# Transformer block with adaptive modulation, attention and four-expert mixture MLP

A Trainium2 kernel in raw Bass, and a series of changes to it. Each change is traced through the code, then its result is given.

The kernel runs three parts in turn: `setup` normalises and modulates the input and forms the values, `attention` handles eight groups of four heads, and `experts` does the output projection, the gate and four experts. In the projections and the gate, matrix operands are split into high and low parts, and seven products per tile rebuild the precision. In `attention` each group takes sixteen steps, and `plan` tells the compute engines which maxima, projections, row turns and output turns belong to a step. Scores alternate between two PSUM tensors, maxima between two others, and projections, row transposes and output transposes share `misc`. Counting semaphores order all of it: a wait names the total that must have been reached by the previous user of a buffer.

## The inputs

The reference program's inputs, by name, type and shape:

~~~text
x: float32 [2, 1024, 288]
cond_1152: float32 [2, 288]
L0_cond_w_adaln: float32 [288, 1728]
L0_cond_b_adaln: float32 [1728]
L0_cond_w_qkv: float32 [288, 864]
L0_cond_b_qkv: float32 [864]
L0_cond_w_proj: float32 [288, 288]
L0_cond_b_proj: float32 [288]
L0_cond_w_gate: float32 [288, 4]
L0_cond_w1: float32 [4, 288, 1152]
L0_cond_b1: float32 [4, 1152]
L0_cond_w2: float32 [4, 1152, 288]
L0_cond_b2: float32 [4, 288]
~~~

## The kernel

This version passes the check below. Parts that the changes do not touch are left out, as marked.

~~~python
from contextlib import ExitStack
import concourse.bass as bass
from concourse import mybir
ALU = mybir.AluOpType
ACT = mybir.ActivationFunctionType
AX = mybir.AxisListType
F32 = mybir.dt.float32
F32R = mybir.dt.float32r
P = 128
B, N, C = 2, 1024, 288
T = B * N
NT = T // P
NH, HD = 16, 18
HP = 32
HA = HD + 1
GH = 4
NG = NH // GH
GG = B * NG
GC = GH * HD
HALF = N // 2
KT = N // P
QT = HALF // P
MOD = 6 * C
NE, H = 4, 1152
HT = H // P
CH = 512
NCH = T // CH
TCH = CH // P
REM = C - 2 * P
LN_EPS = 1e-6
SCALE = HD ** -0.5
SH_MSA, SC_MSA = 0, C
G_MSA, SH_MLP, SC_MLP, G_MLP = 0, C, 2 * C, 3 * C
PRODUCTS = [(0, 0, 0, 0), (0, 1, 0, 1), (0, 2, 0, 2), (0, 0, 1, 0), (0, 1, 1, 1), (1, 0, 0, 0), (1, 1, 0, 1)]
def f32(ap):
    return ap.bitcast(F32)
# ... lines 37 to 50 left out
LOADS = 5
def rounds(*stages, extra=None):
    for r in range(NT + max(d for d, _ in stages)):
        for d, stage in stages:
            if 0 <= r - d < NT:
                stage(r - d)
        if extra:
            extra(r)
def build_kernel(nc, x, cond, w_adaln, b_adaln, w_qkv, b_qkv, w_proj, b_proj, w_gate, w1, b1, w2, b2, out):
    outer = ExitStack()
    def sb(stack, name, shape, dt=F32):
        return stack.enter_context(nc.sbuf_tensor(name, shape, dt))
    def pb(stack, name, shape, dt=F32):
        return stack.enter_context(nc.psum_tensor(name, shape, dt))
    def sem(stack, name):
        return stack.enter_context(nc.semaphore(name))
    o_dram = nc.dram_tensor("o_scratch", (GG, 2, P, QT * GC), F32, kind="Internal").ap()
# ... lines 68 to 98 left out
def split_group_weights(eng, wqk, g):
    wqk_raw, wqk_hi, wqk_lo, _, w_ld, w_split, _ = wqk
    eng.wait_ge(w_ld, 16 * 6 * (g + 1))
    hi = wqk_hi[:, :, :, :, 0:HD].rearrange("p k a h d -> p (k a) h d")
    lo = wqk_lo[:, :, :, :, 0:HD].rearrange("p k a h d -> p (k a) h d")
    raw = wqk_raw[:].rearrange("p k a (h d) -> p (k a) h d", d=HD)
    eng.tensor_copy(hi, raw).then_inc(w_split, 1)
    eng.wait_ge(w_split, 4 * g + 1)
    eng.tensor_tensor(lo, raw[:, 0:4], f32(hi[:, 0:4]), ALU.subtract).then_inc(w_split, 1)
    for i, q in enumerate((1, 3)):
        r = slice(q * HP, q * HP + REM)
        eng.wait_ge(w_split, 4 * g + 2 + i)
        eng.tensor_tensor(hi[r, 4:6], raw[r, 4:6], f32(hi[r, 4:6]), ALU.subtract).then_inc(w_split, 1)
    eng.wait_ge(w_split, 4 * g + 4)
def setup(nc, sb, pb, sem, xt, cond, w_adaln, b_adaln, w_qkv, b_qkv, x_hi, x_lo, mod_late, ident, half_neg, v_aug,
          wqk):
    ctx = ExitStack()
    KC, KN = 96, 3
    wqk_raw, wqk_hi, wqk_lo, bqk, w_ld, _, bias_ld = wqk
    with ctx:
# ... lines 119 to 168 left out
        MOD_BLOCKS = [(b, j) for b in range(B) for j in (1, 0)] + [(b, j) for b in range(B) for j in range(2, 6)]
        EARLY = 2 * C
        block = ctx.enter_context(nc.Block())
        @block.sync
        def _(sp):
            for b in range(B):
                sp.dma_start(cond_t[:, :, b], cond[b].rearrange("(k p) -> p k", p=KC)).then_inc(cond_ld, 16)
            for part, cols in enumerate((slice(0, EARLY), slice(EARLY, MOD))):
                sp.dma_start(wa[0:KC, :, cols], w_adaln[:, cols].rearrange("(k p) n -> p k n", p=KC))\
                  .then_inc(wa_ld[part], 16)
                sp.dma_start(wa[KC:KC + 1, KN - 1, cols], b_adaln[cols].rearrange("(a n) -> a n", a=1))\
                  .then_inc(wa_ld[part], 16)
                if part == 0:
                    for i in range(0, NT, 4):
                        sp.dma_start(x_in[:, i:i + 4], xt[:, i:i + 4]).then_inc(x_ld[i // 4], 16)
            load_group_weights(sp, w_qkv, wqk_raw, w_ld, 0)
            sp.wait_ge(bias_zero, 2)
            for h in range(GH):
                for a in range(2):
                    for b in range(B):
                        sp.dma_start(bqk[h * HP:h * HP + HD, b * NG:(b + 1) * NG, a],
                                     b_qkv[a * C:(a + 1) * C].rearrange("(g h d) -> h d g", h=GH, d=HD)[h])\
                          .then_inc(bias_ld, 16)
        @block.gpsimd
        def _(pool):
            nc.gpsimd.memset(ident[:], 0.0).then_inc(const_ok, 1)
            nc.gpsimd.memset(half_neg[:], -0.5).then_inc(const_ok, 1)
            pool.wait_ge(const_ok, 2)
            nc.gpsimd.affine_select(out=ident[:], in_=ident[:], compare_op=ALU.not_equal, fill=1.0, base=0,
                                    pattern=[[-1, P]], channel_multiplier=1).then_inc(const_ok, 1)
            pool.wait_ge(wv_ld, 16 * LOADS)
            split_weights(pool, wv_hi[:], wv_lo[:], wv_raw[:], (wv_ok, 0))
            nc.gpsimd.memset(bqk[:, :, 0], 0.0).then_inc(bias_zero, 1)
            nc.gpsimd.memset(bqk[:, :, 1], 1.0).then_inc(bias_zero, 1)
            nc.gpsimd.memset(f32(wqk_hi[:]), 0.0).then_inc(bias_zero, 1)
            nc.gpsimd.memset(f32(wqk_lo[:]), 0.0).then_inc(bias_zero, 1)
            for b in range(B):
                s = slice(b * KT, (b + 1) * KT)
                pool.wait_ge(veps_ok, b + 1)
                nc.gpsimd.tensor_tensor(rstd[:, s], veps[:, s], half_neg[:, s], ALU.pow).then_inc(rstd_ok, 1)
            def add_shift(t):
                pool.wait_ge(xm_ok, t + 1)
                if t >= 4:
                    pool.wait_ge(t_ok, t - 3)
                nc.gpsimd.tensor_tensor(h[:, t % 4, 0:C], xm[:, t % 2], mod_early[:, t // KT, SH_MSA:SH_MSA + C],
                                        ALU.add).then_inc(h_ok, 1)
            rounds((2, add_shift))
            pool.wait_ge(bias_zero, 4)
            split_group_weights(pool, wqk, 0)
        @block.scalar
        def _(act):
            load_rows(act, wv_raw, w_qkv[:, 2 * C:3 * C], wv_ld)
            act.dma_start(bv[:], b_qkv[2 * C:3 * C].rearrange("(a n) -> a n", a=1).broadcast_to([P, C]))\
               .then_inc(bv_ld, 16)
            act.wait_ge(cond_ld, 32)
            nc.scalar.activation(sig[:], cond_t[:], ACT.Exp, scale=-1.0).then_inc(exp_ok, 1)
            def normalise(t):
                act.wait_ge(shift_ok, 2 * (t // KT) + 2)
                if t >= 2:
                    act.wait_ge(xm_ok, t - 1)
                nc.scalar.activation(xn[:, t % 2], x_in[:, t], ACT.Identity, scale=rstd[:, t:t + 1],
                                     bias=shift[:, t:t + 1]).then_inc(xn_ok, 1)
            def remainder(t):
                act.wait_ge(h_ok, t + 1)
                rem = h[:, t % 4, 2 * P:C].unsqueeze(1).broadcast_to([P, 3, REM])
                nc.scalar.copy(h[:, t % 4, C:3 * P].rearrange("p (q c) -> p q c", q=3), rem).then_inc(rem_ok, 1)
            def high_part(t):
                act.wait_ge(t_ok, t + 1)
                nc.scalar.copy(x_hi[:, :, t * P:(t + 1) * P], t_ps[t % 3][:]).then_inc(hi_ok, 1)
            rounds((5, high_part), (3, remainder), (0, normalise))
        @block.vector
        def _(dve):
# ... lines 241 to 268 left out
            def modulation(i):
                b, j = MOD_BLOCKS[i]
                dve.wait_ge(mod_mm, i + 1)
                dst = mod_early[:, b, j * C:(j + 1) * C] if j < 2 else mod_late[:, b, (j - 2) * C:(j - 1) * C]
                nc.vector.tensor_scalar(dst, mod_ps[i % 3][:, 0:C], 1.0 if j in (1, 4) else 0.0, None, ALU.add)\
                  .then_inc(mod_ok, 1)
            moments(0)
# ... lines 276 to 294 left out
            def values(t):
                dve.wait_ge(v_mm, t + 1)
                nc.vector.tensor_tensor(v_aug[:, t, :, 0:HD], v_ps[t % 2][:, 0:C].rearrange("p (h d) -> p h d", d=HD),
                                        bv[:].rearrange("p (h d) -> p h d", d=HD), ALU.add).then_inc(v_ok, 1)
            def late_modulation(r):
                if 2 * B + r < len(MOD_BLOCKS):
                    modulation(2 * B + r)
            rounds((8, values), (6, low_parts), (1, scale), extra=late_modulation)
        @block.tensor
        def _(pe):
            def modulation(i):
                b, j = MOD_BLOCKS[i]
                if i in (0, 2 * B):
                    pe.wait_ge(wa_ld[i // (2 * B)], 32)
                if i >= 3:
                    pe.wait_ge(mod_ok, i - 2)
                for k in range(KN):
                    rows = slice(0, KC + (k == KN - 1))
                    mm = nc.tensor.matmul(mod_ps[i % 3][:, 0:C], silu_b[rows, k, b], wa[rows, k, j * C:(j + 1) * C],
                                          start=(k == 0), stop=(k == KN - 1))
                mm.then_inc(mod_mm, 1)
            pe.wait_ge(silu_ok, KN + 1)
            for i in range(2 * B):
                modulation(i)
            pe.wait_ge(const_ok, 3)
            pe.wait_ge(wv_ok, 4)
            def transposes(t):
                pe.wait_ge(rem_ok, t + 1)
                if t >= 3:
                    pe.wait_ge(lo_ok, t - 2)
                for k in range(3):
                    mm = nc.tensor.transpose(t_ps[t % 3][:, k], h[:, t % 4, k * P:(k + 1) * P], ident[:])
                mm.then_inc(t_ok, 1)
            def values(t):
                pe.wait_ge(lo_ok, t + 1)
                if t >= 2:
                    pe.wait_ge(v_ok, t - 1)
                for i, (xs, xk, ws, wk) in enumerate(PRODUCTS):
                    mm = nc.tensor.matmul(v_ps[t % 2][:, 0:C], (x_hi, x_lo)[xs][:, xk, t * P:(t + 1) * P],
                                          (wv_hi, wv_lo)[ws][:, wk], start=(i == 0), stop=(i == 6))
                mm.then_inc(v_mm, 1)
            def late_modulation(r):
                if 2 * B + r < len(MOD_BLOCKS):
                    modulation(2 * B + r)
            rounds((7, values), (4, transposes), extra=late_modulation)
STEPS = 2 * KT
MAXIMA = GH * QT
def plan(g):
    tiles, proj, rows, outs = ([[] for _ in range(STEPS)] for _ in range(4))
    def spread(group, first_tile, first_step, counts):
        for st, n in enumerate(counts, first_step):
            tiles[st] += [(group, first_tile + i) for i in range(n)]
            first_tile += n
    if g == 0:
        spread(0, MAXIMA, 0, (3, 3, 3, 3, 2, 2))
        spread(1, 0, 7, (4, 4, 4, 4, 4, 3, 3, 3, 3))
        rows[5], rows[11], outs[12] = [(0, 1)], [(1, 0)], [(0, 0)]
        for u, st in enumerate((0, 1, 2, 3)):
            proj[st] = [(1, u)]
        for u, st in enumerate((9, 10, 13, 14)):
            proj[st] = [(2, u)]
    else:
        outs[2], outs[10], rows[1] = [(g - 1, 1)], [(g, 0)], [(g, 1)]
        if g + 1 < GG:
            spread(g + 1, 0, 2, (3, 3, 2, 3, 2, 3, 2, 2, 2, 2, 2, 2, 2, 2))
            rows[9] = [(g + 1, 0)]
        if g + 2 < GG:
            for u, st in enumerate((4, 6, 8, 11)):
                proj[st] = [(g + 2, u)]
    return tiles, proj, rows, outs
def attention(nc, sb, pb, sem, w_qkv, x_hi, x_lo, ident, v_aug, wqk, o_dram):
    ctx = ExitStack()
    with ctx:
        wqk_raw, wqk_hi, wqk_lo, bqk, w_ld, w_split, bias_ld = wqk
        proj_f = sb(ctx, "proj_f", [P, 2, HALF])
        parts = sb(ctx, "parts", [P, 4, 2, HALF], F32R)
        Q_LO, Q_HI, K_HI, K_LO = range(4)
        rows_dram = nc.dram_tensor("rows_scratch", (GG, 2, 2, GH * QT, P), F32, kind="Internal").ap()
        stack = [sb(ctx, f"stack{i}", [3 * HP, GH, 2, 2, HALF], F32R) for i in range(2)]
        negmax = sb(ctx, "negmax", [P, 2, 2, GH * QT])
        rows_hi = sb(ctx, "rows_hi", [GH * QT, 2, P], F32R)
        rows_lo = sb(ctx, "rows_lo", [GH * QT, 2, P], F32R)
        probs = sb(ctx, "probs", [P, 2, GH, HALF])
        o_sb = sb(ctx, "o_sb", [P, 2, HALF])
        rsum = sb(ctx, "rsum", [P, 2, QT * GH])
        o_norm = sb(ctx, "o_norm", [P, 2, QT * GH, HD])
        s_ps = [pb(ctx, f"s_ps{i}", [P, HALF]) for i in range(2)]
        m_ps = [pb(ctx, f"m_ps{i}", [P, N]) for i in range(2)]
        o_ps = pb(ctx, "o_ps", [P, HALF])
        misc = pb(ctx, "misc", [P, HALF])
        zero_ok = sem(ctx, "zero_ok")
        proj_mm = sem(ctx, "proj_mm")
        proj_ok = sem(ctx, "proj_ok")
        parts_ok = sem(ctx, "parts_ok")
# ... lines 389 to 403 left out
        block = ctx.enter_context(nc.Block())
        def low_part(eng, g, u):
            n = 4 * g + u
            half, a = u // 2, u % 2
            eng.wait_ge(proj_ok, n + 1)
            eng.tensor_tensor(parts[:, (Q_LO, K_LO)[a], half], proj_f[:, u % 2], f32(parts[:, (Q_HI, K_HI)[a], half]),
                              ALU.subtract).then_inc(parts_ok, 1)
        def max_tile(m):
            return m // MAXIMA, (m // QT) % GH, m % QT
        @block.sync
        def _(sp):
            def load_w(g):
                if g < GG:
                    sp.wait_ge(w_split, 4 * g)
                    load_group_weights(sp, w_qkv, wqk_raw, w_ld, g)
            def load_stack(g):
                s = g % 2
                sp.wait_ge(parts_ok, 4 * (g + 1))
                if g >= 2:
                    sp.wait_ge(score_mm, 64 * (g - 1))
                n = HP if g < 2 else HA
                for h in range(GH):
                    for q, kinds in enumerate((slice(Q_HI, K_HI + 1), slice(Q_HI, K_LO + 1, 2), slice(Q_LO, K_HI + 1, 2))):
                        sp.dma_start(f32(stack[s][q * HP:q * HP + n, h]).rearrange("p a b n -> p a (b n)"),
                                     f32(parts[h * HP:h * HP + n, kinds]).rearrange("p a b n -> p a (b n)"))\
                          .then_inc(stack_ld[h], 16)
            def load_rows_of_max(g, half):
                n, s = 2 * g + half, g % 2
                sp.wait_ge(rows_step, 2 * (n + 1))
                for part, rows in enumerate((rows_hi, rows_lo)):
                    sp.dma_start(rows_dram[g, half, part], f32(rows[:, half])).then_inc(rows_st[half], 16)
                sp.wait_ge(rows_st[half], 32 * (g + 1))
                for part, q in enumerate((0, 2)):
                    sp.dma_start(f32(stack[s][q * HP + HD:q * HP + HA, :, 0, half]),
                                 rows_dram[g, half, part].rearrange("(a h t) n -> a h (t n)", a=1, h=GH))\
                      .then_inc(rows_ld[half], 16)
            def store(g, half):
                n = 2 * g + half
                sp.wait_ge(out_ok, n + 1)
                sp.dma_start(o_dram[g, half], o_norm[:, half].rearrange("p t d -> p (t d)")).then_inc(out_st[half], 16)
            load_w(1)
            load_stack(0)
            load_rows_of_max(0, 0)
            for g in range(GG):
                if g + 1 < GG:
                    load_stack(g + 1)
                if g == 0:
                    load_rows_of_max(0, 1)
                    load_w(2)
                else:
                    load_rows_of_max(g, 1)
                    store(g - 1, 1)
                if g + 1 < GG:
                    load_rows_of_max(g + 1, 0)
                store(g, 0)
                load_w(g + 3)
            store(GG - 1, 1)
            for half in range(2):
                sp.wait_ge(out_st[half], 16 * GG)
        @block.gpsimd
        def _(pool):
            def split_w(g):
                if g < GG:
                    pool.wait_ge(proj_mm, 4 * g)
                    split_group_weights(pool, wqk, g)
            split_w(1)
            for g in range(GG):
                for st in range(STEPS):
                    for unit in plan(g)[1][st]:
                        low_part(pool, *unit)
                        if unit[1] == 3:
                            split_w(unit[0] + 1)
        @block.scalar
        def _(act):
            act.sem_inc(exp_free, 2)
            act.wait_ge(bias_ld, 16 * 16)
            def project(g, u):
                n = 4 * g + u
                half, a = u // 2, u % 2
                act.wait_ge(proj_mm, n + 1)
                if u == 0:
                    for h in range(GH):
                        act.wait_ge(stack_ld[h], 48 * g)
                if n >= 2:
                    act.wait_ge(parts_ok, n - 1)
                nc.scalar.activation(parts[:, (Q_HI, K_HI)[a], half], misc[:], ACT.Identity, bias=bqk[:, g, a:a + 1])
                nc.scalar.activation(proj_f[:, u % 2], misc[:], ACT.Identity, bias=bqk[:, g, a:a + 1])\
                  .then_inc(proj_ok, 1)
            def out_of_bank(g, half):
                n = 2 * g + half
                act.wait_ge(pv_free, 2 + 16 * g + KT * (half + 1))
                if n >= 2:
                    act.wait_ge(out_mm, n - 1)
                nc.scalar.copy(o_sb[:, half], o_ps[:]).then_inc(o_evac, 1)
            for u in range(4):
                project(0, u)
            for g in range(GG):
                for st in range(STEPS):
                    for h in range(GH):
                        n = 64 * g + 4 * st + h
                        if h == 2:
                            if st == 0 and g >= 1:
                                out_of_bank(g - 1, 1)
                            if st == KT:
                                out_of_bank(g, 0)
                            if st >= 1:
                                for unit in plan(g)[1][st - 1]:
                                    project(*unit)
                        act.wait_ge(score_mm, n + 1)
                        if h == 0:
                            act.wait_ge(pv_free, 16 * g + st + 1)
                        nc.scalar.activation(probs[:, st % 2, h], s_ps[h % 2][:], ACT.Exp, scale=SCALE)\
                          .then_inc(exp_free, 1)
            out_of_bank(GG - 1, 1)
        @block.vector
        def _(dve):
            nc.vector.memset(o_ps[:], 0.0).then_inc(zero_ok, 1)
            dve.sem_inc(max_free, 2)
            def maximum(g, m):
                half = m // 16
                n = 32 * g + m
                dve.wait_ge(max_mm, n + 1)
                nc.vector.tensor_reduce(negmax[:, half, g % 2, m % 16:m % 16 + 1],
                                        m_ps[m % 2][:], AX.X, ALU.max, negate=True).then_inc(max_free, 1)
            def rows(g, half):
                n = 2 * g + half
                dve.wait_ge(rows_mm, n + 1)
                if g >= 1:
                    dve.wait_ge(rows_ld[half], 32 * g)
                nc.vector.tensor_copy(rows_hi[:, half], misc[0:GH * QT, 0:P]).then_inc(rows_step, 1)
                dve.wait_ge(rows_step, 2 * n + 1)
                nc.vector.tensor_tensor(rows_lo[:, half], misc[0:GH * QT, 0:P], f32(rows_hi[:, half]),
                                        ALU.subtract).then_inc(rows_step, 1)
            def normalise(g, half):
                n = 2 * g + half
                o = misc[:].rearrange("p (t c) -> p t c", c=HP)
                dve.wait_ge(out_mm, n + 1)
                nc.vector.reciprocal(rsum[:, half], o[:, :, HD]).then_inc(rsum_ok, 1)
                dve.wait_ge(rsum_ok, n + 1)
                if g >= 1:
                    dve.wait_ge(out_st[half], 16 * g)
                nc.vector.tensor_tensor(o_norm[:, half], o[:, :, 0:HD],
                                        rsum[:, half].unsqueeze(2).broadcast_to([P, QT * GH, HD]),
                                        ALU.mult).then_inc(out_ok, 1)
            for u in range(4):
                low_part(dve, 0, u)
            for m in range(MAXIMA):
                maximum(0, m)
            rows(0, 0)
            for g in range(GG):
                for tiles, _, row_turns, out_turns in zip(*plan(g)):
                    for tile in tiles:
                        maximum(*tile)
                    for turn in row_turns:
                        rows(*turn)
                    for turn in out_turns:
                        normalise(*turn)
            normalise(GG - 1, 1)
        @block.tensor
        def _(pe):
            pe.sem_inc(pv_free, 2)
            last_use = [None]
            def take_misc(next_use):
                if last_use[0] is not None:
                    s, v = last_use[0]
                    pe.wait_ge(s, v)
                last_use[0] = next_use
            def project(g, u):
                half, a = u // 2, u % 2
                take_misc((proj_ok, 4 * g + u + 1))
                if u == 0:
                    pe.wait_ge(w_split, 4 * (g + 1))
                tok = (g // NG) * N + half * HALF
                for i, (xs, xk, ws, wk) in enumerate(PRODUCTS):
                    w = (wqk_hi, wqk_lo)[ws][:, wk, a].rearrange("p h d -> p (h d)")
                    mm = nc.tensor.matmul(misc[:], w, (x_hi, x_lo)[xs][:, xk, tok:tok + HALF],
                                          start=(i == 0), stop=(i == 6))
                mm.then_inc(proj_mm, 1)
            def maximum(g, m):
                half, h, qt = max_tile(m)
                n, s = 32 * g + m, g % 2
                if half == 0 and qt == 0:
                    pe.wait_ge(stack_ld[h], 48 * (g + 1))
                pe.wait_ge(max_free, n + 1)
                for kh in range(2):
                    mm = nc.tensor.matmul(m_ps[m % 2][:, kh * HALF:(kh + 1) * HALF],
                                          stack[s][:, h, 0, half, qt * P:(qt + 1) * P], stack[s][:, h, 1, kh],
                                          start=True, stop=True)
                mm.then_inc(max_mm, 1)
            def rows(g, half):
                n = 2 * g + half
                take_misc((rows_step, 2 * (n + 1)))
                pe.wait_ge(max_free, 2 + 32 * g + 16 * (half + 1))
                nc.tensor.transpose(misc[0:GH * QT, 0:P], negmax[:, half, g % 2], ident[:]).then_inc(rows_mm, 1)
            def outputs(g, half):
                n = 2 * g + half
                take_misc((out_ok, n + 1))
                pe.wait_ge(o_evac, n + 1)
                for t in range(QT):
                    mm = nc.tensor.transpose(misc[:, t * P:(t + 1) * P], o_sb[:, half, t * P:(t + 1) * P], ident[:])
                mm.then_inc(out_mm, 1)
            def scores(g, st, heads):
                half, kt, s = st // KT, st % KT, g % 2
                if kt == 0:
                    pe.wait_ge(rows_ld[half], 32 * (g + 1))
                for h in heads:
                    n = 64 * g + 4 * st + h
                    pe.wait_ge(exp_free, n + 1)
                    nc.tensor.matmul(s_ps[h % 2][:], stack[s][:, h, 1, kt // QT, (kt % QT) * P:(kt % QT + 1) * P],
                                     stack[s][:, h, 0, half], start=True, stop=True).then_inc(score_mm, 1)
            def values(g, st):
                half, kt = st // KT, st % KT
                pe.wait_ge(exp_free, 2 + 64 * g + 4 * (st + 1))
                if kt == 0:
                    n = 2 * g + half
                    if isinstance(n, int) and n == 0:
                        pe.wait_ge(zero_ok, 1)
                    else:
                        pe.wait_ge(o_evac, n)
                tile = (g // NG) * KT + kt
                for h in range(GH):
                    mm = nc.tensor.matmul(o_ps[h * HP:h * HP + HA], v_aug[:, tile, (g % NG) * GH + h],
                                          probs[:, st % 2, h], start=(kt == 0), stop=(kt == KT - 1))
                mm.then_inc(pv_free, 1)
            for u in range(4):
                project(0, u)
            for m in range(MAXIMA):
                maximum(0, m)
            rows(0, 0)
            for g in range(GG):
                for st, (tiles, units, row_turns, out_turns) in enumerate(zip(*plan(g))):
                    scores(g, st, (0, 1))
                    for tile in tiles[:1]:
                        maximum(*tile)
                    if st >= 1:
                        values(g, st - 1)
                    elif g >= 1:
                        values(g - 1, STEPS - 1)
                    for tile in tiles[1:2]:
                        maximum(*tile)
                    scores(g, st, (2, 3))
                    for tile in tiles[2:]:
                        maximum(*tile)
                    for turn in row_turns:
                        rows(*turn)
                    for turn in out_turns:
                        outputs(*turn)
                    for unit in units:
                        project(*unit)
            values(GG - 1, STEPS - 1)
            outputs(GG - 1, 1)
def experts(nc, sb, pb, sem, xt, ot, o_dram, w_proj, b_proj, w_gate, w1, b1, w2, b2, x_hi, x_lo, mod_late, ident,
            half_neg):
    ctx = ExitStack()
    PIECE = 3 * P
    PIECES = 6
    x1_dram = nc.dram_tensor("x1_scratch", (P, NT, C), F32, kind="Internal").ap()
    with ctx:
        w1_hi = [sb(ctx, "w1_hi0", [P, 3, H], F32R)]
# ... lines 663 to 674 left out
        b2_ld = sem(ctx, "b2_ld")
        def load_piece(eng, e, i):
            n = PIECES * e + i
            buf = w_raw[:, i % 2]
            if n >= 2:
                eng.wait_ge(piece_ok, n - 1)
            if i < 3:
                c = slice(i * PIECE, (i + 1) * PIECE)
                eng.dma_start(buf[:, 0:2], w1[e, 0:2 * P, c].rearrange("(k p) n -> p k n", p=P))\
                   .then_inc(piece_ld[i % 2], 16)
                for q in range(4):
                    eng.dma_start(buf[q * HP:q * HP + REM, 2], w1[e, 2 * P:C, c]).then_inc(piece_ld[i % 2], 16)
            else:
                r = slice((i - 3) * PIECE, (i - 2) * PIECE)
                eng.dma_start(buf[:, :, 0:C], w2[e, r].rearrange("(k p) n -> p k n", p=P))\
                   .then_inc(piece_ld[i % 2], 16)
# ... lines 691 to 696 left out
        def high_piece(copy, eng, e, i):
            loads = (LOADS, 2 * LOADS, 2 * LOADS + 1) if i % 2 == 0 else (LOADS, LOADS + 1, LOADS + 2)
            eng.wait_ge(piece_ld[i % 2], 16 * (loads[2] * e + loads[i // 2]))
            raw, hi, _ = piece(e, i)
            copy(hi, raw).then_inc(piece_hi, 1)
# ... lines 702 to 716 left out
        between(nc, sb, pb, sem, xt, o_dram, w_proj, b_proj, w_gate, b1, b2, x_hi, x_lo, mod_late, ident, half_neg,
                x1_dram, b1c, b2b, cw, b1_ld, b2_ld, load_piece, high_piece, low_piece, PIECES)
        w1_hi.append(sb(ctx, "w1_hi1", [P, 3, H], F32R))
        w1_lo.append(sb(ctx, "w1_lo1", [P, 2, H], F32R))
        w2_hi.append(sb(ctx, "w2_hi1", [P, HT, C], F32R))
        w2_lo.append(sb(ctx, "w2_lo1", [P, HT, C], F32R))
        mixture(nc, sb, pb, sem, ot, x_hi, x_lo, mod_late, x1_dram, w1_hi, w1_lo, w2_hi, w2_lo, b1c, b2b, cw,
                b1_ld, b2_ld, piece_ok, load_piece, high_piece, low_piece, PIECES)
def between(nc, sb, pb, sem, xt, o_dram, w_proj, b_proj, w_gate, b1, b2, x_hi, x_lo, mod_late, ident, half_neg,
            x1_dram, b1c, b2b, cw, b1_ld, b2_ld, load_piece, high_piece, low_piece, PIECES):
    ctx = ExitStack()
    with ctx:
# ... lines 729 to 773 left out
        y_mm = sem(ctx, "y_mm")
        xb_ok = sem(ctx, "xb_ok")
        gy_ok = sem(ctx, "gy_ok")
        x1_ok = sem(ctx, "x1_ok")
# ... lines 778 to 784 left out
        tx_mm = sem(ctx, "tx_mm")
        hi_ok = sem(ctx, "hi_ok2")
        lo_ok = sem(ctx, "lo_ok2")
        gate_mm = sem(ctx, "gate_mm")
        gate_step = sem(ctx, "gate_step")
        gexp_ok = sem(ctx, "gexp_ok")
        def pieces(first, what):
            def extra(r):
                if r >= first and (r - first) % 3 == 0 and (r - first) // 3 < PIECES:
                    what((r - first) // 3)
            return extra
        block = ctx.enter_context(nc.Block())
        @block.sync
        def _(sp):
            def load(t):
                b, half, qt = t // KT, (t % KT) // QT, t % QT
                if t >= 4:
                    sp.wait_ge(to_mm, t - 3)
                sp.dma_start(o_in[:, t % 4, 0:C].rearrange("p (g c) -> p g c", g=NG),
                             o_dram[b * NG:(b + 1) * NG, half, :, qt * GC:(qt + 1) * GC]
                             .rearrange("g p c -> p g c")).then_inc(o_ld[t % 4], 16)
            def load_x(t):
                if t >= 4:
                    sp.wait_ge(xb_ok, t - 3)
                sp.dma_start(x_in[:, t % 4], xt[:, t]).then_inc(xr_ld[t % 4], 16)
            def store(t):
                sp.wait_ge(x1_ok, t + 1)
                sp.dma_start(x1_dram[:, t], x1[:, t % 4]).then_inc(x1_st[t % 4], 16)
            rounds((7, store), (2, load_x), (0, load), extra=pieces(2, lambda i: load_piece(sp, 0, i)))
            for i in range(4):
                sp.wait_ge(x1_st[i], 16 * (NT // 4))
        @block.gpsimd
        def _(pool):
            for b in range(B):
                pool.wait_ge(bp_ld, 16)
                nc.gpsimd.tensor_tensor(bpg[:, b], bp[:], mod_late[:, b, G_MSA:G_MSA + C], ALU.mult)\
                  .then_inc(bpg_ok, 1)
            pool.wait_ge(bpg_ok, B)
            def gated_bias(t):
                pool.wait_ge(xr_ld[t % 4], 16 * (t // 4 + 1))
                if t >= 4:
                    pool.wait_ge(x1_ok, t - 3)
                nc.gpsimd.tensor_tensor(xb[:, t % 4], x_in[:, t % 4], bpg[:, t // KT], ALU.add).then_inc(xb_ok, 1)
            def add_x(t):
                pool.wait_ge(gy_ok, t + 1)
                pool.wait_ge(xb_ok, t + 1)
                if t >= 4:
                    pool.wait_ge(x1_st[t % 4], 16 * (t // 4))
                    pool.wait_ge(xc_ok, t - 3)
                nc.gpsimd.tensor_tensor(x1[:, t % 4], xb[:, t % 4], gy[:, t % 2], ALU.add).then_inc(x1_ok, 1)
            def root(t):
                pool.wait_ge(veps_ok, t + 1)
                nc.gpsimd.tensor_tensor(rstd[:, t:t + 1], veps[:, t:t + 1], half_neg[:, t:t + 1], ALU.pow)\
                  .then_inc(rstd_ok, 1)
            rounds((10, root), (6, add_x), (5, gated_bias), extra=pieces(5, lambda i: low_piece(pool, 0, i)))
        @block.scalar
        def _(act):
            load_rows(act, wp_raw, w_proj, wp_ld)
            load_rows(act, wg_raw, w_gate, wg_ld)
            act.dma_start(bp[:], b_proj.rearrange("(a n) -> a n", a=1).broadcast_to([P, C])).then_inc(bp_ld, 16)
            act.dma_start(b1c[:], b1.rearrange("e (t p) -> p e t", p=P)).then_inc(b1_ld, 16)
            act.dma_start(b2b[:], b2.rearrange("(a e) n -> a e n", a=1).broadcast_to([P, NE, C])).then_inc(b2_ld, 16)
            def remainder(src, buf):
                rem = src[:, buf, 2 * P:C].unsqueeze(1).broadcast_to([P, 3, REM])
                return nc.scalar.copy(src[:, buf, C:3 * P].rearrange("p (q c) -> p q c", q=3), rem)
            def attn_remainder(t):
                act.wait_ge(o_ld[t % 4], 16 * (t // 4 + 1))
                remainder(o_in, t % 4).then_inc(orem_ok, 1)
            def attn_high(t):
                act.wait_ge(to_mm, t + 1)
                if t >= 3:
                    act.wait_ge(y_mm, t - 2)
                nc.scalar.copy(ot_hi[:, t % 3], to_ps[t % 3][:]).then_inc(ohi_ok, 1)
            def x_remainder(t):
                act.wait_ge(h_ok, t + 1)
                remainder(h, t % 4).then_inc(rem_ok, 1)
            def x_high(t):
                act.wait_ge(tx_mm, t + 1)
                nc.scalar.copy(x_hi[:, :, t * P:(t + 1) * P], tx_ps[t % 2][:]).then_inc(hi_ok, 1)
            rounds((14, x_high), (12, x_remainder), (2, attn_high), (0, attn_remainder),
                   extra=pieces(4, lambda i: high_piece(nc.scalar.copy, act, 0, i)))
            act.wait_ge(gate_step, 1 + 18 + 2)
            nc.scalar.activation(weight[:], shifted[:], ACT.Exp).then_inc(gexp_ok, 1)
        @block.vector
        def _(dve):
# ... lines 870 to 884 left out
            def moments(t):
                dve.wait_ge(x1_ok, t + 1)
                nc.vector.bn_stats(stats[:, t % 2], x1[:, t % 4]).then_inc(stat_ok, 1)
# ... lines 888 to 905 left out
            def x_low(t):
# ... lines 907 to 909 left out
                nc.vector.tensor_tensor(x_hi[2 * HP:P, 2, s], tx_ps[t % 2][2 * HP:P, 2], f32(x_hi[2 * HP:P, 2, s]),
                                        ALU.subtract).then_inc(lo_ok, 1)
            rounds((15, x_low), (11, modulate), (9, variance_and_centre), (8, mean_and_variance), (7, moments),
                   (5, gate), (3, attn_low))
            step = 0
# ... lines 915 to 923 left out
            pairs = [(i, j) for i in range(NE) for j in range(i + 1, NE)]
            for n, (i, j) in enumerate(pairs):
                then(nc.vector.tensor_tensor(ge[:, n], logits[:, :, i], logits[:, :, j], ALU.is_ge))
                then(nc.vector.tensor_tensor(rank[:, :, j], rank[:, :, j], ge[:, n], ALU.add))
# ... lines 928 to 938 left out
        def _(pe):
            def attn_transposes(t):
                pe.wait_ge(orem_ok, t + 1)
                if t >= 3:
                    pe.wait_ge(olo_ok, t - 2)
                for k in range(3):
                    mm = nc.tensor.transpose(to_ps[t % 3][:, k], o_in[:, t % 4, k * P:(k + 1) * P], ident[:])
                mm.then_inc(to_mm, 1)
            def project(t):
                pe.wait_ge(olo_ok, t + 1)
                if t == 0:
                    pe.wait_ge(wp_ok, 4)
                if t >= 2:
                    pe.wait_ge(gy_ok, t - 1)
                for i, (xs, xk, ws, wk) in enumerate(PRODUCTS):
                    mm = nc.tensor.matmul(y_ps[t % 2][:, 0:C], (ot_hi, ot_lo)[xs][:, t % 3, xk], (wp_hi, wp_lo)[ws][:, wk],
                                          start=(i == 0), stop=(i == 6))
                mm.then_inc(y_mm, 1)
            def x_transposes(t):
                pe.wait_ge(rem_ok, t + 1)
                if t >= 2:
                    pe.wait_ge(lo_ok, t - 1)
                for k in range(3):
                    mm = nc.tensor.transpose(tx_ps[t % 2][:, k], h[:, t % 4, k * P:(k + 1) * P], ident[:])
                mm.then_inc(tx_mm, 1)
            def gate(t):
                pe.wait_ge(lo_ok, t + 1)
                if t == 0:
                    pe.wait_ge(wg_ok, 4)
                for i, (xs, xk, ws, wk) in enumerate(PRODUCTS):
                    mm = nc.tensor.matmul(gate_ps[:, t], (x_hi, x_lo)[xs][:, xk, t * P:(t + 1) * P],
                                          (wg_hi, wg_lo)[ws][:, wk], start=(i == 0), stop=(i == 6))
                mm.then_inc(gate_mm, 1)
            rounds((16, gate), (13, x_transposes), (4, project), (1, attn_transposes))
def mixture(nc, sb, pb, sem, ot, x_hi, x_lo, mod_late, x1_dram, w1_hi, w1_lo, w2_hi, w2_lo, b1c, b2b, cw,
            b1_ld, b2_ld, piece_ok, load_piece, high_piece, low_piece, PIECES):
    ctx = ExitStack()
    RING = 3
    LAG = 2
    assert HT % RING == 0
    with ctx:
# ... lines 980 to 1010 left out
        def _(sp):
            for e in range(1, NE):
                for i in range(PIECES):
                    load_piece(sp, e, i)
            for t in range(NT):
                if t >= 2:
                    sp.wait_ge(res_ok, t - 1)
                sp.dma_start(x1[:, t % 2], x1_dram[:, t]).then_inc(x1_ld[t % 2], 16)
                if t >= 1:
                    sp.wait_ge(res_ok, t)
                    sp.dma_start(ot[:, t - 1], res[:, (t - 1) % 2]).then_inc(out_st[(t - 1) % 2], 16)
            sp.wait_ge(res_ok, NT)
            sp.dma_start(ot[:, NT - 1], res[:, (NT - 1) % 2]).then_inc(out_st[(NT - 1) % 2], 16)
            for i in range(2):
                sp.wait_ge(out_st[i], 16 * NT // 2)
        @block.gpsimd
        def _(pool):
            pool.sem_inc(add_ok, TCH)
            for e in range(NE):
                for c in range(NCH):
                    if e + 1 < NE and c < 3:
                        if c == 0 and e >= 1:
                            pool.wait_ge(down_mm, RING + HT * NCH * e)
                        for i in (2 * c, 2 * c + 1):
                            high_piece(nc.gpsimd.tensor_copy, pool, e + 1, i)
                            low_piece(pool, e + 1, i)
                    for t in range(TCH):
                        tile = TCH * c + t
                        n = NT * e + tile
                        pool.wait_ge(bias_ok, n + 1)
                        pool.wait_ge(part_ok, TCH + n + 1)
                        nc.gpsimd.tensor_tensor(acc[:, tile], acc[:, tile], part[:, t], ALU.add).then_inc(add_ok, 1)
        @block.scalar
        def _(act):
            act.sem_inc(gelu_ok, RING)
            act.sem_inc(part_ok, TCH)
            act.wait_ge(b1_ld, 16)
            for e in range(NE):
                def chunk(c, n, e=e):
                    for ht in range(HT):
                        k = n * HT + ht
                        act.wait_ge(up_mm, k + 1)
                        act.wait_ge(split_ok, k + 1)
                        nc.scalar.activation(hid[:, ht % RING], h_ps[ht % RING][:], ACT.Gelu_apprx_tanh,
                                             bias=b1c[:, e, ht:ht + 1]).then_inc(gelu_ok, 1)
                    act.wait_ge(down_mm, RING + (n + 1) * HT)
                    for t in range(TCH):
                        act.wait_ge(add_ok, n * TCH + t + 1)
                        nc.scalar.activation(part[:, t], y_ps[t][:, 0:C], ACT.Copy,
                                             scale=cw[:, c * TCH + t, e:e + 1]).then_inc(part_ok, 1)
                chunks(act, e, chunk)
# ... lines 1062 to 1133 left out
_INS = ["x", "cond_1152", "L0_cond_w_adaln", "L0_cond_b_adaln", "L0_cond_w_qkv", "L0_cond_b_qkv", "L0_cond_w_proj",
        "L0_cond_b_proj", "L0_cond_w_gate", "L0_cond_w1", "L0_cond_b1", "L0_cond_w2", "L0_cond_b2"]
def kernel(**inputs):
# ... lines 1137 to 1141 left out
    for name in _INS:
        a = np.ascontiguousarray(inputs[name])
        arrays[f"in_{name}"] = a
        args.append(nc.dram_tensor(f"in_{name}", a.shape, mybir.dt.from_np(a.dtype), kind="ExternalInput").ap())
    out = nc.dram_tensor("out", (B, N, C), F32, kind="ExternalOutput").ap()
# ... lines 1147 to 1150 left out
~~~

## The check

Each version is built for the chip and then run in the instruction-level simulator with its race detector on. The run must end, and the outputs must be finite and agree with the reference within bounds. A version can fail by a data race (a PSUM bank conflict among them), a semaphore race, a deadlock, NaN or inf, wrong values, a read of memory that it has not written, or a refusal by the build. The simulator fills memory that was never written with NaN and refuses most reads of bytes that still belong to an earlier tile.

## Change 1, to the kernel above

~~~diff
--- before.py
+++ after.py
@@ -467,6 +467,9 @@
                     pool.wait_ge(proj_mm, 4 * g)
                     split_group_weights(pool, wqk, g)
             split_w(1)
+            for u in range(4):
+                low_part(pool, 1, u)
+            split_w(2)
             for g in range(GG):
                 for st in range(STEPS):
                     for unit in plan(g)[1][st]:
~~~

On `pool` in `attention`, the change adds four `low_part(pool, 1, u)` calls and one `split_w(2)` between `split_w(1)` and the loop over groups, leaving that loop and `plan` as printed. Two things are to be checked: whether `parts_ok` receives exactly the increments per group that `load_stack` and `project` count on, and whether `split_group_weights` runs once per group so that `w_split` matches its waits.

`low_part` ends in `.then_inc(parts_ok, 1)`. The vector engine gives four for group 0 and the new loop four for group 1, so the count stands at 8. `plan(0)` still holds `proj[st] = [(1, u)]` for steps 0 to 3, so the printed loop repeats those calls and reaches 12 before any low part of group 2 exists. `load_stack(2)` waits for that total, so the count is wrong. That transfer is also held by `score_mm` 64, the end of group 0, while the repeats on `pool` wait on nothing outstanding.

`setup` and `split_w(1)` leave `w_split` at 8, and the new `split_w(2)` takes it to 12. At step 3 `unit[1] == 3` calls `split_w(2)` again, with `proj_mm` and `w_ld` already high enough. `eng.tensor_copy(hi, raw)` rewrites `wqk_hi`; then `eng.wait_ge(w_split, 4 * g + 1)` asks for 9 against 12 and passes before the copy has counted. The subtraction into `lo` reads `wqk_hi` with nothing ordering it after that write.

Verdict: it fails with a data race.

Result: the version failed with a data race.

~~~text
RaceCondition: Single-core race (core 0)
READ(wqk_hi) without proper synchronization with prior op WRITE(wqk_hi) which is Pool instruction #55, but this READ is only synchronized with Pool instructions through #50.
Prior Instruction I-1145 :  PL TensorCopy wait:S[w_ld]>=288 out=[dt.float32r@wqk_hi_set:[[768, 128], [32, 24], [1, 18]]] in=[dt.float32@wqk_raw_set:[[432, 128], [1, 432]]]  update:S[w_split]++1
Current Instruction I-1147 :  PL TensorTensor wait:S[w_split]>=9 out=[dt.float32r@wqk_lo_set:[[512, 128], [32, 16], [1, 18]]] in=[dt.float32@wqk_raw_set:[[432, 128], [1, 288]], dt.float32@wqk_hi_set:[[768, 128], [32, 16], [1, 18]]] op=AluOpType.subtract  update:S[w_split]++1
~~~

## Change 2, to the kernel above

~~~diff
--- before.py
+++ after.py
@@ -339,6 +339,7 @@
             rounds((7, values), (4, transposes), extra=late_modulation)
 STEPS = 2 * KT
 MAXIMA = GH * QT
+LATE = 4
 def plan(g):
     tiles, proj, rows, outs = ([[] for _ in range(STEPS)] for _ in range(4))
     def spread(group, first_tile, first_step, counts):
@@ -347,19 +348,20 @@
             first_tile += n
     if g == 0:
         spread(0, MAXIMA, 0, (3, 3, 3, 3, 2, 2))
-        spread(1, 0, 7, (4, 4, 4, 4, 4, 3, 3, 3, 3))
+        spread(1, 0, 7, (3, 3, 4, 4, 4, 3, 3, 2, 2))
         rows[5], rows[11], outs[12] = [(0, 1)], [(1, 0)], [(0, 0)]
         for u, st in enumerate((0, 1, 2, 3)):
             proj[st] = [(1, u)]
         for u, st in enumerate((9, 10, 13, 14)):
             proj[st] = [(2, u)]
     else:
-        outs[2], outs[10], rows[1] = [(g - 1, 1)], [(g, 0)], [(g, 1)]
+        outs[1], outs[11], rows[2] = [(g - 1, 1)], [(g, 0)], [(g, 1)]
+        spread(g, 2 * MAXIMA - LATE, 0, (2, 2))
         if g + 1 < GG:
-            spread(g + 1, 0, 2, (3, 3, 2, 3, 2, 3, 2, 2, 2, 2, 2, 2, 2, 2))
-            rows[9] = [(g + 1, 0)]
+            spread(g + 1, 0, 2, (2, 2, 2, 2, 2, 2, 2, 2, 2, 2, 2, 2, 2, 2))
+            rows[10] = [(g + 1, 0)]
         if g + 2 < GG:
-            for u, st in enumerate((4, 6, 8, 11)):
+            for u, st in enumerate((4, 6, 8, 13)):
                 proj[st] = [(g + 2, u)]
     return tiles, proj, rows, outs
 def attention(nc, sb, pb, sem, w_qkv, x_hi, x_lo, ident, v_aug, wqk, o_dram):
@@ -477,16 +479,17 @@
         def _(act):
             act.sem_inc(exp_free, 2)
             act.wait_ge(bias_ld, 16 * 16)
-            def project(g, u):
-                n = 4 * g + u
+            def project_high(g, u):
                 half, a = u // 2, u % 2
-                act.wait_ge(proj_mm, n + 1)
+                act.wait_ge(proj_mm, 4 * g + u + 1)
                 if u == 0:
                     for h in range(GH):
                         act.wait_ge(stack_ld[h], 48 * g)
+                nc.scalar.activation(parts[:, (Q_HI, K_HI)[a], half], misc[:], ACT.Identity, bias=bqk[:, g, a:a + 1])
+            def project(g, u):
+                n, a = 4 * g + u, u % 2
                 if n >= 2:
                     act.wait_ge(parts_ok, n - 1)
-                nc.scalar.activation(parts[:, (Q_HI, K_HI)[a], half], misc[:], ACT.Identity, bias=bqk[:, g, a:a + 1])
                 nc.scalar.activation(proj_f[:, u % 2], misc[:], ACT.Identity, bias=bqk[:, g, a:a + 1])\
                   .then_inc(proj_ok, 1)
             def out_of_bank(g, half):
@@ -496,19 +499,23 @@
                     act.wait_ge(out_mm, n - 1)
                 nc.scalar.copy(o_sb[:, half], o_ps[:]).then_inc(o_evac, 1)
             for u in range(4):
+                project_high(0, u)
                 project(0, u)
             for g in range(GG):
                 for st in range(STEPS):
+                    units = plan(g)[1][st - 1] if st >= 1 else []
+                    for unit in units:
+                        project_high(*unit)
                     for h in range(GH):
                         n = 64 * g + 4 * st + h
+                        if h == 1:
+                            for unit in units:
+                                project(*unit)
                         if h == 2:
                             if st == 0 and g >= 1:
                                 out_of_bank(g - 1, 1)
                             if st == KT:
                                 out_of_bank(g, 0)
-                            if st >= 1:
-                                for unit in plan(g)[1][st - 1]:
-                                    project(*unit)
                         act.wait_ge(score_mm, n + 1)
                         if h == 0:
                             act.wait_ge(pv_free, 16 * g + st + 1)
~~~

The change defers each later group's last `LATE` maxima into that group's own first steps, shifts several turns in `plan`, and splits the scalar `project` into `project_high` and `project`. Two things are to be checked: whether every tile of a group reaches `negmax` once and before `rows(g, 1)` reads it, and whether `project_high` writes `parts` only after all readers of the previous group's values have finished.

`plan(0)` lists 3+3+4+4+4+3+3+2+2 = 28 tiles of group 1, and each later `plan(g)` lists fourteen twos, 28, of group g + 1. `spread(g, 2 * MAXIMA - LATE, 0, (2, 2))` adds 28 to 31 at steps 0 and 1. Every group gets 32, once, in rising `32 * g + m`, on tensor and vector alike. For g >= 1 `rows(g, 1)` moves to step 2, where its transpose waits for `max_free` 2 + 32(g + 1), all reductions of the group. `stack[s]` is reloaded only after `score_mm` covers the whole group, and `load_rows_of_max(g, 0)` writes only half 0 of its query side, so the late maxima, which lie in half 1, still read their own operands.

`project_high` writes the high slots of `parts`. Their readers are the previous group's `low_part` calls and `load_stack` transfers. Those transfers start after that group's four `parts_ok` counts, and at u == 0 `project_high` waits for `stack_ld[h]` 48 * g on all heads before writing. The `parts_ok` wait left in `project` guards `proj_f[:, u % 2]`. `proj_ok` rises after both reads of `misc`, so `take_misc` still protects it.

Verdict: it passes the check.

Result: the version passed the check.

## Change 3, on top of change 2

~~~diff
--- before.py
+++ after.py
@@ -639,16 +639,18 @@
             rows(0, 0)
             for g in range(GG):
                 for st, (tiles, units, row_turns, out_turns) in enumerate(zip(*plan(g))):
-                    scores(g, st, (0, 1))
+                    scores(g, st, (0,))
                     for tile in tiles[:1]:
                         maximum(*tile)
+                    scores(g, st, (1,))
                     if st >= 1:
                         values(g, st - 1)
                     elif g >= 1:
                         values(g - 1, STEPS - 1)
+                    scores(g, st, (2,))
                     for tile in tiles[1:2]:
                         maximum(*tile)
-                    scores(g, st, (2, 3))
+                    scores(g, st, (3,))
                     for tile in tiles[2:]:
                         maximum(*tile)
                     for turn in row_turns:
~~~

In the tensor engine's step loop, the change issues the four `scores` heads one at a time, with maxima and `values` placed between them. Two things are to be checked: whether each `exp_free` wait can be met given the scalar engine's order of exponentials, `project` and `out_of_bank`, and whether each score matmul writes `s_ps[h % 2]` only after the exponential that last read it has completed.

Score n = 64 * g + 4 * st + h waits for `exp_free` n + 1. The count starts at 2, so this asks for exponentials through n - 2: head 0 needs head 2 of the previous step, head 2 needs head 0 of this one. The scalar engine runs `project_high`, exponential 0, `project`, exponential 1, then `out_of_bank`. Exponential 0 needs `pv_free` 16 * g + st + 1, values through step st - 2, issued a step earlier. `out_of_bank` needs the previous step's `values`, which the tensor engine issues between heads 1 and 2 and which waits only on that previous step's exponentials. `project_high` needs a projection issued before head 0, and `project` the low part of the unit two before it. No wait points back at itself.

Heads n and n - 2 share `s_ps[h % 2]`, and the last reader is exponential n - 2, whose own instruction raises `exp_free`. Reaching n + 1 means it has completed. The heads keep the order 0, 1, 2, 3, and the Trainium skill, "TensorE: Matmul & The Clock Gate", states that matmuls complete in program order, so `score_mm` still counts them correctly. Interposed maxima write `m_ps`, and `values` writes `o_ps`.

Verdict: it passes the check.

Result: the version passed the check.

## Change 4, on top of change 3

~~~diff
--- before.py
+++ after.py
@@ -340,6 +340,7 @@
 STEPS = 2 * KT
 MAXIMA = GH * QT
 LATE = 4
+AHEAD = 24
 def plan(g):
     tiles, proj, rows, outs = ([[] for _ in range(STEPS)] for _ in range(4))
     def spread(group, first_tile, first_step, counts):
@@ -347,12 +348,10 @@
             tiles[st] += [(group, first_tile + i) for i in range(n)]
             first_tile += n
     if g == 0:
-        spread(0, MAXIMA, 0, (3, 3, 3, 3, 2, 2))
-        spread(1, 0, 7, (3, 3, 4, 4, 4, 3, 3, 2, 2))
-        rows[5], rows[11], outs[12] = [(0, 1)], [(1, 0)], [(0, 0)]
-        for u, st in enumerate((0, 1, 2, 3)):
-            proj[st] = [(1, u)]
-        for u, st in enumerate((9, 10, 13, 14)):
+        spread(0, AHEAD, 0, (2, 2, 2, 2))
+        spread(1, 0, 5, (3, 3, 3, 3, 3, 3, 2, 2, 2, 2, 2))
+        rows[4], rows[10], outs[11] = [(0, 1)], [(1, 0)], [(0, 0)]
+        for u, st in enumerate((1, 3, 6, 8)):
             proj[st] = [(2, u)]
     else:
         outs[1], outs[11], rows[2] = [(g - 1, 1)], [(g, 0)], [(g, 1)]
@@ -445,13 +444,13 @@
                 sp.dma_start(o_dram[g, half], o_norm[:, half].rearrange("p t d -> p (t d)")).then_inc(out_st[half], 16)
             load_w(1)
             load_stack(0)
+            load_w(2)
             load_rows_of_max(0, 0)
             for g in range(GG):
                 if g + 1 < GG:
                     load_stack(g + 1)
                 if g == 0:
                     load_rows_of_max(0, 1)
-                    load_w(2)
                 else:
                     load_rows_of_max(g, 1)
                     store(g - 1, 1)
@@ -469,6 +468,9 @@
                     pool.wait_ge(proj_mm, 4 * g)
                     split_group_weights(pool, wqk, g)
             split_w(1)
+            for u in range(4):
+                low_part(pool, 1, u)
+            split_w(2)
             for g in range(GG):
                 for st in range(STEPS):
                     for unit in plan(g)[1][st]:
@@ -498,9 +500,9 @@
                 if n >= 2:
                     act.wait_ge(out_mm, n - 1)
                 nc.scalar.copy(o_sb[:, half], o_ps[:]).then_inc(o_evac, 1)
-            for u in range(4):
-                project_high(0, u)
-                project(0, u)
+            for g, u in [(g, u) for g in range(2) for u in range(4)]:
+                project_high(g, u)
+                project(g, u)
             for g in range(GG):
                 for st in range(STEPS):
                     units = plan(g)[1][st - 1] if st >= 1 else []
@@ -557,6 +559,8 @@
             for m in range(MAXIMA):
                 maximum(0, m)
             rows(0, 0)
+            for m in range(MAXIMA, AHEAD):
+                maximum(0, m)
             for g in range(GG):
                 for tiles, _, row_turns, out_turns in zip(*plan(g)):
                     for tile in tiles:
@@ -636,7 +640,11 @@
                 project(0, u)
             for m in range(MAXIMA):
                 maximum(0, m)
+                if m % 4 == 3:
+                    project(1, m // 4)
             rows(0, 0)
+            for m in range(MAXIMA, AHEAD):
+                maximum(0, m)
             for g in range(GG):
                 for st, (tiles, units, row_turns, out_turns) in enumerate(zip(*plan(g))):
                     scores(g, st, (0,))
~~~

The change moves group 1's projections, low parts and the split of group 2's weights ahead of the main loop, runs `AHEAD` maxima there, and reschedules group 0 in `plan`. Two things are to be checked: whether `load_w(2)`, `split_w(2)` and `load_rows_of_max(0, 0)` wait only on work that can complete before them, and whether `tensor`, `scalar`, `vector` and `pool` take every tile and unit once in matching order.

`load_w(2)` waits for `w_split` 8, which `split_w(1)` reaches from `proj_mm` 4 and the weights of `load_w(1)`, both earlier. `split_w(2)` needs those new weights and `proj_mm` 8. The eighth projection follows maximum 15 on tensor. Before it, scalar `project(1, u)` needs `parts_ok` 3 + u, fed by vector and by the `low_part(pool, 1, u)` calls ahead of `split_w(2)`; `project_high(1, 0)` needs `stack_ld` 48 from `load_stack(0)`, already issued. `load_rows_of_max(0, 0)` waits for `rows(0, 0)`, which needs 16 maxima and `proj_ok` 8. No circle forms.

Vector and tensor both take maxima 0 to 15, `rows(0, 0)`, maxima 16 to 23, then 24 to 31 at steps 0 to 3, before `rows[4]`. Group 1 gets 18 + 10 = 28 tiles from step 5, 18 of them by `rows[10]`, and four more in `plan(1)`. `plan(0)` no longer lists units of group 1, so the prologues hold their only turns. Units (2, u) at steps 1, 3, 6 and 8 occur once on tensor, scalar and `pool`, and (2, 3) triggers the only `split_w(3)`.

Verdict: it passes the check.

Result: the version passed the check.

## Change 5, on top of change 3

~~~diff
--- before.py
+++ after.py
@@ -348,7 +348,7 @@
             first_tile += n
     if g == 0:
         spread(0, MAXIMA, 0, (3, 3, 3, 3, 2, 2))
-        spread(1, 0, 7, (3, 3, 4, 4, 4, 3, 3, 2, 2))
+        spread(1, 0, 7, (4, 4, 4, 4, 4, 3, 3, 3, 3))
         rows[5], rows[11], outs[12] = [(0, 1)], [(1, 0)], [(0, 0)]
         for u, st in enumerate((0, 1, 2, 3)):
             proj[st] = [(1, u)]
~~~

In group 0's branch of `plan`, the change replaces the counts of `spread(1, 0, 7, ...)`, so that the tiles of group 1 listed there go from 28 to 32. Two things are to be checked: whether group 1's tiles across `plan(0)` and `plan(1)` cover each maximum exactly once, and whether the `max_mm` and `max_free` thresholds computed from `32 * g + m` match the increments issued before them.

The new counts sum to 20 + 12 = 32, so `plan(0)` lists maxima 0 to 31 of group 1, the last three at step 15. `plan(1)` still executes `spread(g, 2 * MAXIMA - LATE, 0, (2, 2))`, which lists 28 to 31 again at steps 0 and 1. Four maxima are taken twice.

Maximum n = 32 * g + m waits for `max_free` n + 1; the count starts at 2, so this proves reductions through n - 2. The first pass ends with n = 63, proving reductions through 61. The repeat of m = 28 has n = 60, and its threshold is already met. It writes `m_ps[0]`, last used by n = 62, whose reduction is proven only at 65. Step 15 has no row, output or projection turn to wait on. The matmul can write the bank while vector reads it, which the Trainium skill, "PSUM — Partial Sum Buffer", lists as an unarbitrated collision. Vector's own repeat passes `max_mm` just as falsely, but it queues behind reductions 62 and 63; the tensor write does not.

Verdict: it fails with a data race.

Result: the version failed with a data race.

~~~text
PsumBankConflict: PSUM bank conflict (core 0): PE WRITE(m_ps0) and the earlier DVE READ(m_ps0) both use PSUM bank 2, partitions 0-31, and nothing orders them: the earlier instruction is DVE instruction #198 and engine PE is only synchronized with DVE instructions through #197. Two engines may not access one 2048-byte PSUM bank within the same 32-partition quadrant at the same time, reads included and whether or not their bytes overlap (here partitions 0-127 on DVE and 0-127 on PE): the bank is one single-ported RAM per partition and the hardware does not arbitrate. On trn2 the NEFF runs to completion and NRT reports TRAINIUM_NC_ERROR_TYPE_PSUM_COLLISION (NRT_EXEC_COMPLETED_WITH_ERR, code 1004), a colliding read can return corrupted data and a colliding Activation or DVE write is mostly dropped; measured for every pairing of a PE write, an Activation read or write and a DVE read or write in one block, clean across quadrants and across banks. Order the two with a semaphore wait, or put them on different banks. (neuron-cc's scheduler fences such pairs, in a pass concourse does not run; Tile serializes the accesses to each PSUM bank.)
[cut]
~~~

## Change 6, to the kernel above

~~~diff
--- before.py
+++ after.py
@@ -443,13 +443,13 @@
                 sp.dma_start(o_dram[g, half], o_norm[:, half].rearrange("p t d -> p (t d)")).then_inc(out_st[half], 16)
             load_w(1)
             load_stack(0)
+            load_w(2)
             load_rows_of_max(0, 0)
             for g in range(GG):
                 if g + 1 < GG:
                     load_stack(g + 1)
                 if g == 0:
                     load_rows_of_max(0, 1)
-                    load_w(2)
                 else:
                     load_rows_of_max(g, 1)
                     store(g - 1, 1)
~~~

On the sync engine in `attention`, the change moves `load_w(2)` from after `load_rows_of_max(0, 1)` to between `load_stack(0)` and `load_rows_of_max(0, 0)`. Two things are to be checked: whether the `w_split` value that `load_w(2)` waits for is reached without any transfer `sp` issues later, and whether `split_group_weights` for group 1 has finished reading `wqk_raw` when that load overwrites it.

`load_w(2)` waits for `w_split` 8. Four counts come from `split_group_weights(pool, wqk, 0)` in `setup`, and four from `split_w(1)`, the first work of `pool` in `attention`. That split needs `w_ld` 192, completed by `load_w(1)` earlier on `sp`, and `proj_mm` 4, from the four `project(0, u)` that open the tensor stream. Those release `misc` through scalar `project(0, u)`, where `stack_ld` is asked for 48 * 0 and `parts_ok` is fed by `low_part(dve, 0, u)`. No transfer that `sp` issues later is involved, so the wait is met and `load_rows_of_max(0, 0)` follows.

`split_group_weights` has four instructions reading `raw`, each raising `w_split` by one and each later one waiting for the count before it. Reaching 8 means all four of group 1 have completed, so `wqk_raw` has no reader when the load overwrites it. The load's 96 counts arrive after `pool` has passed 192, and make 288 for `split_w(2)`. That split still waits for `proj_mm` 8, so `wqk_hi` and `wqk_lo` outlive group 1's projections. With the line gone from the `g == 0` branch, group 2 is loaded once.

Verdict: it passes the check.

Result: the version passed the check.
